# A change to a kernel

A Trainium2 kernel in raw Bass. Each change is traced through the code before it is run; then its result is given, and at the end why.

## The inputs

From the reference program:

~~~python
kernel_name = 'mk_decoder_preln_d2_seqx_r4_7f8960'
~~~

The reference program's inputs, by name, type and shape:

~~~text
x: float32 [16, 512, 256]
ctx_1024: float32 [16, 64, 256]
fside_BxSxS2_0: float32 [16, 512, 64]
mask_BxSxS2_bf1: bool [16, 512, 64]
mask_BxSxS2_ik1: int32 [16, 512, 64]
L0_attn_norm_w: float32 [256]
L0_attn_A_w: float32 [256, 256]
L0_attn_A_b: float32 [256]
L0_attn_B_w: float32 [256, 256]
L0_attn_C_w: float32 [256, 256]
L0_attn_D_w: float32 [256, 256]
L0_attn_out_w: float32 [256, 256]
L0_attn_out_b: float32 [256]
L0_xattn_Wq: float32 [256, 256]
L0_xattn_bq: float32 [256]
L0_xattn_Wk: float32 [256, 256]
L0_xattn_bk: float32 [256]
L0_xattn_Wv: float32 [256, 256]
L0_xattn_bv: float32 [256]
L0_xattn_Wo: float32 [256, 256]
L0_xattn_bo: float32 [256]
L0_ffn_W: float32 [256, 256]
L0_ffn_b: float32 [256]
L0_ffn_V_r: float32 [256, 32]
L0_ffn_C: float32 [256, 32]
L1_attn_W_ih: float32 [80, 256]
L1_attn_W_hh: float32 [80, 20]
L1_attn_b_ih: float32 [80]
L1_attn_b_hh: float32 [80]
L1_attn_W_mu: float32 [3, 20]
L1_attn_b_mu: float32 [3]
L1_attn_W_sig: float32 [1, 20]
L1_attn_b_sig: float32 [1]
L1_xattn_wq_k: float32 [256, 256]
L1_xattn_wq_b: float32 [256]
L1_xattn_wk_k: float32 [256, 256]
L1_xattn_wk_b: float32 [256]
L1_xattn_wv_k: float32 [256, 256]
L1_xattn_wv_b: float32 [256]
L1_xattn_wo_k: float32 [256, 256]
L1_xattn_wo_b: float32 [256]
L1_ffn_w_router: float32 [8, 256]
L1_ffn_w_fc: float32 [8, 128, 256]
L1_ffn_w_proj: float32 [8, 256, 128]
~~~

## The kernel

This version passes the check below. Parts that the changes do not touch are left out, as marked.

~~~python
from contextlib import ExitStack
import concourse.bass as bass
from concourse import mybir
ALU = mybir.AluOpType
ACT = mybir.ActivationFunctionType
F32 = mybir.dt.float32
BF16 = mybir.dt.bfloat16
I32 = mybir.dt.int32
AX_X = mybir.AxisListType.X
P = 128
B, S, D = 16, 512, 256
SK, H = 64, 16
GB = 4
NC_, NG = S // P, B // GB
NT = GB * P
NH = D // P
NP = H // 2
HD = D // H
PE_ = 20
NE = 8
STEPS = P // NG
EPS = 1e-5
FMAX = 3.3895313892515355e38
VW = 2 * HD + 2
LAYER0_UNITS = (12, 4)
T = NC_ * B * P
LOADS = (16 * (NE * NH + 1), 16 * (NE * NH + 2))
TILE_SLOTS, OUT_SLOTS = 10, 5
TILES = (40, 24, 16, 16)
FIRST_TILE = (0, 40, 64, 80, 96)
SETTLED = (2 * NG, 3 * NG, 3 * NG + 2, NC_ * NG)
STORED = (2 * B * P, 3 * B * P, (3 * B + B // 2) * P, T)
ROOM = (32, 16, 8, 8)
BASE = (0, 304, 464, 544)
ID_ROWS = 79872
def bodies(stage):
    return NG // 2 if stage < 2 or stage > NC_ else NG
def lane_unit(lane, stage, r):
    if stage < 2:
        return 0, stage, 2 * r + lane, 2 * stage + r, 2 * stage + r
    if stage == NC_ + 1:
        n = 3 * NG * lane + r
        return 1, NC_ - 1, 2 * r + 1 - lane, n, LAYER0_UNITS[lane] + n
    if lane == 0:
        return 0, stage, r, NG * (stage - 1) + r, NG * (stage - 1) + r
    return 1, stage - 2, r, NG * (stage - 2) + r, NG * (stage - 2) + LAYER0_UNITS[1] + r
def chunks_done(lane, c):
    return 2 * min(c + 1, 2) + (NG * max(c - 1, 0) if lane == 0 else 0)
def phase_of(q, c):
    return max(c - 1, 0) if c < NC_ - 1 else 2 + (q >= SETTLED[2])
def tiles_in(stage, r):
    phase = 0 if stage == NC_ else 3 if stage > NC_ + 1 else 1 + r
    return phase, TILES[phase] // (NG if phase == 0 else 1)
LANES = [[lane_unit(lane, stage, r) for stage in range(NC_ + 2) if lane or stage != NC_ for r in range(bodies(stage))]
         for lane in range(2)]
class LayerNorm:
    def __init__(self, lane, sb, sem):
        name, self.first = f"ln{lane}", LAYER0_UNITS[lane]
        self.stats, self.mv = sb(f"{name}_stats", [P, GB, 6]), sb(f"{name}_mv", [P, GB, 2])
        self.ve, self.rstd = sb(f"{name}_ve", [P, 2, GB]), sb(f"{name}_rstd", [P, 2, GB])
        self.tmp = sb(f"{name}_tmp", [P, 4, GB])
        self.shift = sb(f"{name}_shift", [P, GB])
        self.offset = sem(f"{name}_offset")
        self.small, self.inv = sem(f"{name}_small"), sem(f"{name}_inv")
        self.normed_act, self.normed_dve = sem(f"{name}_normed_act"), sem(f"{name}_normed_dve")
        self.turned, self.landed = sem(f"{name}_turned"), sem(f"{name}_landed")
    def before(self, layer, n, k):
        return 4 * n + k if layer == 0 else 4 * self.first + 2 * n + k - 4
    def before_small(self, layer, n, k):
        return 26 * n + (0, 11, 16, 21)[k] if layer == 0 else 26 * self.first + 10 * n + 5 * (k - 4)
    def before_roots(self, layer, n, k):
        return 5 * n + (0, 2, 3, 4)[k] if layer == 0 else 5 * self.first + 3 * n + k - 4
class Scan:
    def __init__(self, lane, sem):
        self.x_load, self.base_ready, self.p_ready = sem(f"x_load{lane}"), sem(f"base_ready{lane}"), sem(f"p_ready{lane}")
        self.t_act, self.u_ready = sem(f"t_act{lane}"), sem(f"u_ready{lane}")
        self.s_small = sem(f"s_small{lane}")
        self.g_ready, self.projected, self.x_ready = sem(f"g_ready{lane}"), sem(f"projected{lane}"), sem(f"x_ready{lane}")
        self.f_base = sem(f"f_base{lane}")
        self.xg_ready = sem(f"xg_ready{lane}")
        self.x3_store, self.xln_store = sem(f"x3_store{lane}"), sem(f"xln_store{lane}")
class Position:
    def __init__(self, lane, sb, sem):
        name = f"pos{lane}"
        self.x3_load, self.x5_store = sem(f"{name}_x3_load"), sem(f"{name}_x5_store")
        self.history = [sem(f"{name}_history{i}") for i in range(2)]
        self.acted, self.masked, self.turned = sem(f"{name}_acted"), sem(f"{name}_masked"), sem(f"{name}_turned")
        self.landed, self.context = sem(f"{name}_landed"), sem(f"{name}_context")
        self.root, self.x4 = sem(f"{name}_root"), sem(f"{name}_x4")
        self.squares, self.nrm = sb(f"{name}_squares", [P, GB]), sb(f"{name}_nrm", [P, 2, GB])
class Attention:
    def __init__(self, name, sem):
        self.turns, self.lands = sem(f"{name}_turns"), sem(f"{name}_lands")
        self.scores, self.top = sem(f"{name}_scores"), sem(f"{name}_top")
        self.exped, self.summed = sem(f"{name}_exped"), sem(f"{name}_summed")
        self.gated, self.turned, self.exT = sem(f"{name}_gated"), sem(f"{name}_turned"), sem(f"{name}_exT")
        self.pv, self.inv, self.o = sem(f"{name}_pv"), sem(f"{name}_inv"), sem(f"{name}_o")
        self.base, self.done, self.v_load = sem(f"{name}_base"), sem(f"{name}_done"), sem(f"{name}_v_load")
        self.m_load, self.neg = sem(f"{name}_m_load"), sem(f"{name}_neg")
class Tiles:
    def __init__(self, name, sb):
        self.xres, self.xnat = sb(f"{name}_xres", [P, GB, D]), sb(f"{name}_xnat", [P, GB, D])
        self.xT, self.qT = sb(f"{name}_xT", [P, NH, NT]), sb(f"{name}_qT", [P, NH, NT])
        self.kbd = sb(f"{name}_kbd", [P, GB, NH, NE, SK])
        self.vg = sb(f"{name}_vg", [P, GB, NP * VW])
        self.scratch = sb(f"{name}_scratch", [P, 3 * NH * GB * (P + 1)])
        self.ex = [self.scratch[:, i * H * SK:(i + 1) * H * SK].rearrange("p (a k) -> p a k", a=H) for i in range(2)]
        self.exT = self.scratch[:, 2 * H * SK:3 * H * SK].rearrange("p (j a t) -> p j a t", j=2, a=4)
        self.mx, self.sums, self.rs = sb(f"{name}_mx", [P, 4, NE]), sb(f"{name}_sums", [P, 4, NE]), sb(f"{name}_rs", [P, 4, NE])
        self.neg = sb(f"{name}_neg", [P, GB, SK], BF16)
def positive(value):
    return not (isinstance(value, int) and value <= 0)
def norm_steps(k, after, rms=False):
    steps = [("dve", "stat", 2 * k + h, 1.2, after[h:h + 1]) for h in range(2)]
    steps += [("pool", "root", k, 1.0, [("stat", 2 * k + 1)])]
    if rms:
        steps += [("dve", "rms", 0, 1.2, [("root", k)]), ("pool", "root", 9, 1.0, [("rms", 0)])]
    steps += [("dve", "offset", k, 0.35 if rms else 0.2, [("root", 9 if rms else k)])]
    steps += [("act", "norm", 2 * k, 1.2, [("offset", k)]), ("dve", "norm", 2 * k + 1, 1.0, [("offset", k)])]
    steps += [("pe", "turn", 2 * k + h, 0.45, [("norm", 2 * k + h)]) for h in range(2)]
    steps += [("act", "land", 2 * k + h, 0.6, [("turn", 2 * k + 1)]) for h in range(2)]
    return steps
def attention_steps(l, k, one_bank=True):
    steps = [("pe", "query", h, 1.7, [("land", 2 * k + 1)]) for h in range(2)]
    steps += [("act", "qland", h, 0.7, [("query", h)]) for h in range(2)]
    steps += [("dve", "neg", 0, 0.3, [])]
    for u in range(2 * GB):
# ... lines 128 to 145 left out
def layer0_steps():
    steps = norm_steps(0, [], rms=True)
    steps += [("act", "base", 0, 2.4, [("rms", 0)]), ("pool", "brow", 0, 2.3, [("base", 0)]),
              ("sp", "loadx", 0, 0.1, [("base", 0), ("norm", 1)]), ("dve", "carryin", 0, 0.3, [])]
    before = [[], [], [], [("tanh", 0)], [("u", 0)], [("tanh", 1)], [("tanh", 2)], [("tanh", 3)]]
    for m in range(NH):
        for j in range(4):
            steps += [("pe", "product", 4 * m + j, 1.7, [("land", 1)] + before[4 * m + j])]
            if j != 1:
                steps += [("act", "tanh", 3 * m + max(j - 1, 0), 0.6, [("product", 4 * m + j)])]
        steps += [("dve", "u", m, 0.7, [("tanh", 3 * m), ("product", 4 * m + 1)]), ("dve", "a", m, 0.45, [("tanh", 3 * m + 1)])]
    steps += [("dve", "scan", 0, 2.3, [("a", 1), ("u", 1), ("carryin", 0)]), ("dve", "gated", 0, 1.6, [("scan", 0), ("tanh", 5)])]
    steps += [("pe", "out", h, 1.75, [("gated", 0)]) for h in range(2)]
# ... lines 159 to 162 left out
    steps += [("pool", "frow", 0, 2.3, [("norm", 5)])]
    steps += [("pe", "ffn", h, 1.75, [("land", 5)]) for h in range(2)]
    steps += [("dve", "x3", h, 0.7, [("ffn", h), ("frow", 0)]) for h in range(2)]
    steps += norm_steps(3, [("x3", 0), ("x3", 1)])
    steps += [("sp", "store", 0, 0.1, [("norm", 7)]),
              ("pe", "gatein", 0, 1.7, [("land", 7)]), ("act", "gatein", 1, 0.6, [("gatein", 0)])]
    return steps
def row_steps():
    steps = [("pe", "rows", i, 1.3, []) for i in range(NG)]
    steps += [("dve", "rows", 5, 1.0, [("rows", 3)]), ("act", "rows", 4, 0.25, [("rows", 5)]), ("pe", "rows", 6, 0.4, [("rows", 4)]),
              ("act", "rows", 7, 0.3, [("rows", 6)]), ("dve", "rows", 8, 0.45, [("rows", 7)]), ("pe", "rows", 9, 0.3, [("rows", 8)]),
              ("dve", "rows", 10, 0.6, [("rows", 9), ("rows", 4)])]
    return steps
def layer1_steps(c, rows, one_bank, behind=None):
# ... lines 177 to 196 left out
    steps += [("sp", "store", 0, 0.1, [("norm", 11)])]
    steps += [("pe", "router", 0, 2.4, [("land", 11)] + ([(behind, "slot", 0)] if behind is not None else [])), ("dve", "router", 1, 0.4, [("router", 0)]),
              ("act", "router", 2, 0.15, [("router", 1)]), ("dve", "router", 3, 0.5, [("router", 2)]),
              ("pe", "rank", 0, 0.4, [("router", 3)]), ("dve", "slot", 0, 1.4, [("rank", 0)]), ("pool", "ids", 0, 4.0, [("slot", 0)])]
# ... lines 201 to 213 left out
            ("act", "mland", k, 0.38, [("mturn", k), ("mhidden", k - 2)]),
            ("pe", "mhidden", k, 0.5, [("mland", k), ("mleaky", k - 1)]),
            ("act", "mrelu", k, 0.28, [("mhidden", k), ("msquare", k - 1)]),
            ("dve", "mleaky", k, 0.3, [("mrelu", k)]),
            ("act", "msquare", k, 0.3, [("mleaky", k), ("mexpert", k - 2)]),
            ("pe", "mexpert", k, 0.5, [("msquare", k), ("madd", k - 1)]),
            ("dve", "madd", k, 0.42, [("mexpert", k), ("mscatter", k - OUT_SLOTS)]),
            ("pool", "mscatter", k, 1.3, [("madd", k)])]
    return steps
def lstm_steps(count):
    steps = [("pool", "slots", k, 0.55, [("gates", 8 * k - 13)]) for k in range(count // 8)]
    for s in range(count):
        steps += [("pe", "gates", s, 0.34, [("state", s - 1), ("slots", s // 8)]), ("act", "tanh", s, 0.37, [("gates", s)]),
                  ("dve", "cell", s, 0.5, [("tanh", s)]), ("act", "tcell", s, 0.15, [("cell", s)]),
                  ("dve", "state", s, 0.17 if s % 8 < 7 else 0.6, [("tcell", s)])]
    return steps
HOPS = {"pe": 0.15, "act": 0.08, "dve": 0.08, "pool": 0.1, "sp": 0.2, "dma": 7.0, "clock": 0.0}
PACE = {0: (4.0, 0.4), 1: (16.0, 0.6), 2: (4.0, 0.3), 3: (0.0, 0.4), 4: (-18.0, 0.35), 5: (22.0, 0.4), 6: (0.0, 0.4)}
HALVED = ("product", "query", "out", "proj", "ffn", "gated", "base")
TILE_EVERY = (8.5, 4.5, 6.5, 0.5)
TILE_LAG = (0.5, 3.0, 8.0, 0.1)
IDLE, FILL, WARM = 0.3, 0.9, (0, 1, 2, 3, 4, 6)
def planned(stage, rows):
    spreads = range(72, 152, 8) if 1 <= stage <= NC_ else (0,)
    return min((planned_at(stage, rows, spread, window) for spread in spreads for window in (0.2, PACE[stage][1])), key=lambda plan: plan[0])[1]
def planned_at(stage, rows, spread, window):
    recurrence, lead = P // bodies(stage), PACE[stage][0]
    streams = {0: layer0_steps() if stage < NC_ else [], 2: lstm_steps(recurrence) if 1 <= stage <= NC_ else []}
    if stage < 2:
        streams[1] = layer0_steps()
    elif stage <= NC_:
        streams[1] = layer1_steps(stage - 2, rows, True)
    elif stage == NC_ + 1:
        streams[1] = layer1_steps(NC_ - 1, rows, True)
        streams[0] = layer1_steps(NC_ - 1, False, True, behind=1)
    if stage >= NC_:
        phase, count = tiles_in(stage, 0 if rows else 1)
        streams[3] = expert_steps(count, TILE_EVERY[phase], stage == NC_ + 1, TILE_LAG[phase])
    steps, after, last = {}, {}, {}
    for stream, found in streams.items():
        for engine, family, index, takes, needs in found:
            needs = [(stream, x[0], 2 * x[1] + 1 if x[0] in HALVED else x[1]) if len(x) == 2 else x for x in needs if x[-1] >= 0]
            halves = 2 if family in HALVED else 1
            for index in range(halves * index, halves * index + halves):
                key = (stream, family, index)
                if (stream, engine, family) in last:
                    needs = needs + [last[stream, engine, family]]
                last[stream, engine, family] = key
                steps[key] = (engine, takes / halves, needs)
    for key, (engine, takes, needs) in list(steps.items()):
        if key[1] in ("square",) and (1, "rows", 10) in steps:
            needs = [x for x in needs if x[1] != "rows"] + [(1, "rows", 10)]
        elif key[1] == "square":
            needs = [x for x in needs if x[1] != "rows"]
        steps[key] = (engine, takes, needs)
    for key, (_, _, needs) in steps.items():
        for x in needs:
            after.setdefault(x, []).append(key)
    rest = {}
    def remaining(key):
        if key not in rest:
            rest[key] = steps[key][1] + HOPS[steps[key][0]] + max([remaining(x) for x in after.get(key, [])], default=0.0)
        return rest[key]
    start, end, free, order = {}, {}, {}, []
    waiting = set(steps)
    while waiting:
        best = None
        for key in waiting:
            engine, takes, needs = steps[key]
            if any(x in waiting for x in needs):
                continue
            ready = max([end[x] + (HOPS[steps[x][0]] if steps[x][0] != engine else 0.1) for x in needs], default=0.0)
            rank = remaining(key) + lead * key[0]
            if key[0] == 2:
                ready = max(ready, spread * key[2] / recurrence) if key[1] == "gates" else ready
                rank += 1000.0
            elif key[0] == 3:
                rank -= 60.0
            begin = max(ready, free.get(engine, 0.0))
            offer = (round(begin / window), -rank, begin, key)
            if best is None or offer < best:
                best = offer
        key = best[3]
        engine, takes, _ = steps[key]
        start[key], end[key] = best[2], best[2] + takes
        free[engine] = end[key]
        waiting.remove(key)
        if engine not in ("dma", "clock"):
            order.append((engine, *key))
    kept, last = [], 0.0
    for who, *key in order:
        key = tuple(key)
        if who == "pe":
            gap = start[key] - last
            if gap > IDLE and stage in WARM and (not rows or last > end[1, "wturn", 0]):
                kept += [("pe", 3, "warm", i) for i in range(int(gap * FILL / 0.22))]
            last = end[key]
        kept.append((who, *key))
    return max(end.values()), kept
PLANS = {(stage, rows): planned(stage, rows) for stage in range(NC_ + 3) for rows in (False, True)
         if 2 <= stage < NC_ + 2 or not rows}
def positions(lane, c, n):
    return sum(range(1, c + 1)) * NG + (c + 1) * (n - NG * c) if lane else NC_ * n
def histories(lane, i, c, n):
    even, odd = c // 2 + 1, (c + 1) // 2
    if lane == 0:
        return (even, odd)[i % 2] * n
    return (sum(k // 2 + 1 for k in range(c)) * NG + even * (n - NG * c), sum((k + 1) // 2 for k in range(c)) * NG + odd * (n - NG * c))[i % 2]
def unit_number(lane, c, g, n):
    return NG * c + g if c == NC_ - 1 else n
def settled_before(lane, c, g, n):
    if c < NC_ - 1:
        return n
    return (0 if g == 1 else 14) if lane == 0 else (12 if g == 0 else 13)
def run_stages(engine, name, step, lstm_step, expert_step, totals):
    def body(stage, r, rows=False):
        for who, stream, family, index in PLANS[stage, rows]:
            if who == name and stream == 2:
                c, per_body = stage - 1, P // bodies(stage)
                lstm_step(family, index, c, per_body * r, P * c + per_body * r, P * c // 8 + per_body // 8 * r)
            elif who == name and family == "warm":
                step(0, stage, family, index, 0, 0, 0, 0)
            elif who == name and stream == 3:
                phase, count = tiles_in(stage, r)
                expert_step(family, phase, FIRST_TILE[phase] + (count * r if phase == 0 else 0) + index, FIRST_TILE[phase] + index, r)
            elif who == name:
                layer, c, g, n, m = lane_unit(stream, stage, r)
                step(stream, layer, family, index, c, g, n, m)
    for stage in range(2):
        body(stage, 0)
# ... lines 344 to 357 left out
def decoder_program(nc, a, out):
    ctx = ExitStack()
    with ctx:
        def sb(name, shape, dt=F32):
            return ctx.enter_context(nc.sbuf_tensor(name, shape, dt))
        def ps(name, shape, dt=F32):
            return ctx.enter_context(nc.psum_tensor(name, shape, dt))
        def sem(name):
            return ctx.enter_context(nc.semaphore(name))
        x3_dram = nc.dram_tensor("x3_dram", [B, S, D], F32, kind="Internal").ap()
        xln_dram = nc.dram_tensor("xln_dram", [B, S, D], F32, kind="Internal").ap()
        k_dram = nc.dram_tensor("k_dram", [2, P, NH, B, SK], F32, kind="Internal").ap()
        v_dram = nc.dram_tensor("v_dram", [2, B, P, NP * VW], F32, kind="Internal").ap()
        id_dram = nc.dram_tensor("id_dram", [ID_ROWS, 2], I32, kind="Internal").ap()
        x5_dram = nc.dram_tensor("x5_dram", [NC_, B, P, 2 * D], F32, kind="Internal").ap()
# ... lines 373 to 378 left out
        held = sb("held", [1, 1 + TILE_SLOTS + OUT_SLOTS])
        before = sb("before", [P, P], BF16)
        every = sb("every", [P, P], BF16)
        first = [sb(f"first{i}", [P, NE], BF16) for i in range(4)]
# ... lines 383 to 391 left out
        wQ = [sb(f"wQ{l}", [P, NH, D]) for l in range(2)]
        wO = [sb(f"wO{l}", [P, NH, D]) for l in range(2)]
        wF = sb("wF", [P, NH, D])
        wih = sb("wih", [P, NH, 96])
        wcat = sb("wcat", [P, P])
# ... lines 397 to 408 left out
        R = sb("R", [P, B, 3 * P])
# ... lines 410 to 413 left out
        tiles = [Tiles(f"l{l}", sb) for l in range(2)]
# ... lines 415 to 457 left out
        KT = [tiles[l].scratch[:, 0:NH * B * SK].rearrange("p (h b k) -> p h b k", h=NH, b=B) for l in range(2)]
# ... lines 459 to 477 left out
        ln = [LayerNorm(lane, sb, sem) for lane in range(2)]
# ... lines 479 to 498 left out
        NLOAD = 0
# ... lines 500 to 531 left out
        NLOAD = 16 * (len(loads) + len(late_loads))
        block = ctx.enter_context(nc.Block())
        @block.sync
        def _(sp):
# ... lines 536 to 554 left out
            def load_x(lane, c, g, n):
                l0 = scans[lane]
                if n:
                    sp.wait_ge(l0.base_ready, n)
                    sp.wait_ge(ln[lane].normed_act, ln[lane].before(0, n, 0) - 3)
                    sp.wait_ge(ln[lane].normed_dve, ln[lane].before(0, n, 0) - 3)
                sp.dma_start(xin[lane], unit(a["x"], c, g)).then_inc(l0.x_load, 16)
            def load_context(lane, layer, c, g, m):
                t, w = at[lane], tiles[lane]
                if m:
                    sp.wait_ge(t.scores, 2 * GB * m)
                    sp.wait_ge(t.pv, 2 * GB * m)
                    sp.wait_ge(t.neg, m)
                    if layer == 1 and m > LAYER0_UNITS[lane]:
                        sp.wait_ge(t.gated, 2 * GB * (m - LAYER0_UNITS[lane]))
                sp.dma_start(w.vg[:, :, :], v_dram[layer, bass.ds(GB * g, GB), :, :].rearrange("b p n -> p b n")
# ... lines 571 to 580 left out
            def load_history(lane, i, c, g, n):
                used = positions(lane, c, n) + (i - 1 if i >= 2 else 0)
                for k in range(2):
                    sp.wait_ge(scans[k].xln_store, 16 * chunks_done(k, i))
                if lane == 1 and n == 0:
                    sp.wait_ge(scans[1].base_ready, LAYER0_UNITS[1])
                    sp.wait_ge(ln[1].normed_act, ln[1].before(1, 0, 4))
                    sp.wait_ge(ln[1].normed_dve, ln[1].before(1, 0, 4))
                if positive(used):
                    sp.wait_ge(po[lane].context, used)
                sp.dma_start(xln[lane][:, i % 2, :, :], unit(xln_dram, i, g)).then_inc(po[lane].history[i % 2], 16)
            def sp_step(lane, layer, family, index, c, g, n, m):
                l0 = scans[lane]
                later = LANES[lane][m + 1] if m + 1 < len(LANES[lane]) else None
                if family == "store" and layer == 0:
                    sp.wait_ge(ln[lane].normed_act, ln[lane].before(0, n, 4))
                    sp.wait_ge(ln[lane].normed_dve, ln[lane].before(0, n, 4))
                    sp.dma_start(unit(xln_dram, c, g), tiles[lane].xnat[:, :, :]).then_inc(l0.xln_store, 16)
                    sp.dma_start(unit(x3_dram, c, g), tiles[lane].xres[:, :, :]).then_inc(l0.x3_store, 16)
                elif family == "store":
                    sp.wait_ge(ln[lane].normed_act, ln[lane].before(1, n, 5) + 1)
                    sp.wait_ge(ln[lane].normed_dve, ln[lane].before(1, n, 5) + 1)
                    sp.dma_start(x5_dram[c, bass.ds(GB * g, GB), :, 0:D].rearrange("b t d -> t b d"), tiles[lane].xres[:, :, :]).then_inc(po[lane].x5_store, 16)
                    sp.dma_start(x5_dram[c, bass.ds(GB * g, GB), :, D:2 * D].rearrange("b t d -> t b d"), tiles[lane].xnat[:, :, :]).then_inc(po[lane].x5_store, 16)
                elif family == "loadx3":
# ... lines 606 to 609 left out
                    sp.dma_start(tiles[lane].xres[:, :, :], unit(x3_dram, c, g)).then_inc(po[lane].x3_load, 16)
                elif family == "history" and index < NC_:
                    load_history(lane, index, c, g, n)
                elif later is None:
                    return
                elif family == "loadx" and later[0] == 0:
                    load_x(lane, *later[1:4])
                elif family == "loadc":
# ... lines 618 to 637 left out
            for stage in range(NC_ + 3):
                for r in range(bodies(stage) if stage < NC_ + 2 else 1):
                    for who, lane, family, index in PLANS[stage, 2 <= stage < NC_ + 2 and r == 0]:
                        if who == "sp" and lane == 3:
                            phase, count = tiles_in(stage, r)
                            first_tile = FIRST_TILE[phase] + (count * r if phase == 0 else 0) + 2 * index
                            if first_tile == FIRST_TILE[phase]:
                                sp.wait_ge(table_small, 11 * (phase + 1))
                                sp.wait_ge(ids_store, 16 * GB * SETTLED[phase])
                                sp.wait_ge(po[1].x5_store, 32 * (8, 12, 13, 14)[phase])
                                if phase >= 2:
                                    sp.wait_ge(po[0].x5_store, 32 * (phase - 1))
                            load_experts(first_tile)
                        elif who == "sp":
                            layer, c, g, n, m = lane_unit(lane, stage, r)
                            sp_step(lane, layer, family, index, c, g, n, m)
            for i in range(OUT_SLOTS):
                sp.wait_ge(o_store[i], 16 * ((FIRST_TILE[-1] - i + OUT_SLOTS - 1) // OUT_SLOTS))
        @block.tensor
        def _(pe):
            pe.wait_ge(w_load, NLOAD)
            for h in range(NH):
                pe.matmul(banks[0][0][:, h * D:(h + 1) * D], once[0:32, 3, h * P:(h + 1) * P], once[0:32, 2, :],
                              start=True, stop=True)
            pe.matmul(banks[0][1], tri[0:1, :], posl[0:1, :, :].rearrange("p c t -> p (c t)"), start=True, stop=True)
            pe.transpose(banks[0][2][:, 0:P], tri[:, :], ident[:, :]).then_inc(prep_pe, 1)
            n = 0
            for l in range(2):
                for m in range(NH):
                    for j in range(2):
                        if n >= 2:
                            pe.wait_ge(prep_ev, n - 1)
                        for k in range(NH):
                            i = pe.matmul(banks[1][n % 2], kv_w[l][0][:, k, m * P:(m + 1) * P],
                                          ctxA[:, k, 8 * j:8 * j + 8, :].rearrange("p b k -> p (b k)"),
                                          start=(k == 0), stop=(k == NH - 1))
                        i.then_inc(prep_pe, 1)
                        n += 1
            pe.wait_ge(prep_ev, n)
            for l in range(2):
                for b in range(B):
                    v = l * B + b
                    if v >= 2:
                        pe.wait_ge(prep_v, 2 * v - 2)
                    for e in range(2):
                        for k in range(NH):
                            i = pe.matmul(banks[1][v % 2][64 * e:64 * e + 64, 0:D], ctxA[:, k, b, :], kv_w[l][1][:, k, :],
                                          start=(k == 0), stop=(k == NH - 1))
                    i.then_inc(prep_pe, 1)
            pe.wait_ge(prep_done, 1)
            def turn(l, h, src, done):
                for m in range(NH):
                    for b in (2 * h, 2 * h + 1):
                        i = pe.transpose(banks[l][m][:, b * P:(b + 1) * P], src[:, b, m * P:(m + 1) * P], ident[:, :])
                i.then_inc(done, 1)
            def project(l, b, x, w, done):
                for k in range(NH):
                    i = pe.matmul(pairs[l][:, b * D:(b + 1) * D], x[:, k, b * P:(b + 1) * P], w[:, k, :],
                                  start=(k == 0), stop=(k == NH - 1))
                if b % 2:
                    i.then_inc(done, 1)
            def attention_step(l, layer, family, i_, c, n, m):
                t, w = at[l], tiles[l]
                if family == "query":
                    half, k = divmod(i_, 2)
                    if i_ == 0:
                        pe.wait_ge(ln[l].landed, 2 * ln[l].before(layer, n, (1, 4)[layer]) + 2)
                    i = pe.matmul(banks[l][2 - half], wQ[layer][:, k, half * P:(half + 1) * P], w.xT[:, k, :],
                                  start=(k == 0), stop=(k == NH - 1))
                    if k:
                        i.then_inc(t.turns, 1)
                    return
                if family == "oturn":
                    pe.wait_ge(t.o, 2 * GB * m + GB * i_ + GB)
                    if i_ == 0:
                        pe.wait_ge(t.exped, 2 * GB * m + 2 * GB)
                    turn(l, i_, w.xnat, t.turns)
                    return
                if family == "proj":
                    pe.wait_ge(t.lands, 4 * m + 4)
                    project(l, i_, w.xT, wO[layer], t.turns)
                    return
                u, (b, j), N = i_, divmod(i_, 2), 2 * GB * m + i_
                if family == "score":
                    if u < 2:
                        pe.wait_ge(t.lands, 4 * m + u + 1)
                    else:
                        pe.wait_ge(t.exped, N - 1)
                    if u == 0:
                        pe.wait_ge(t.neg, m + 1)
                    pe.matmul(banks[l][j], same[:, :], w.neg[:, b:b + 1, :].broadcast_to([P, NE, SK]), start=True, stop=False)
                    if u == 0:
                        pe.wait_ge(t.m_load, LOADS[0] * n + LOADS[0] if layer == 0 else LOADS[0] * LAYER0_UNITS[l] + LOADS[1] * n + LOADS[1])
                    pe.matmul(banks[l][j], w.qT[:, j, b * P:(b + 1) * P],
                              w.kbd[:, b, j, :, :].rearrange("p a k -> p (a k)"), start=False, stop=True
                              ).then_inc(t.scores, 1)
                elif family == "pturn":
                    if layer == 0:
                        pe.wait_ge(t.exped, N + 1)
                    else:
                        pe.wait_ge(t.gated, 2 * GB * n + i_ + 1)
                    if u and one_bank(l, layer, c):
                        pe.wait_ge(t.o, N)
                    elif u:
                        pe.wait_ge(t.exT, N)
                    for p in range(4):
                        src = w.ex[b % 2][:, 8 * j + 2 * p:8 * j + 2 * p + 2, :].rearrange("p a k -> p (a k)")
                        i = pe.transpose(t_bank[l][:, p * P:(p + 1) * P], src, ident[:, :])
                    i.then_inc(t.turned, 1)
                elif family == "pv":
                    if u == 0:
                        pe.wait_ge(t.v_load, 16 * m + 16)
                    elif not one_bank(l, layer, c):
                        pe.wait_ge(t.o, N)
                    pe.wait_ge(t.exT, N + 1)
                    for p in range(4):
                        q = 4 * j + p
                        i = pe.matmul(o_of(l, layer, c)[:, q * VW:(q + 1) * VW], w.exT[:, j, p, :], w.vg[:, b, q * VW:(q + 1) * VW],
                                      start=True, stop=True)
                    i.then_inc(t.pv, 1)
            def pe_lstm(family, s, c, time, k, pieces):
                if s % 8 == 0:
                    pe.wait_ge(l_in, pieces + s // 8 + 1)
                pe.wait_ge(l_t, k + s + 1)
                pe.matmul(pg[:, 0:B], wcat[:, :], slots[:, s % STEPS, :], start=True, stop=True).then_inc(l_pe, 1)
            def pe_step(lane, layer, family, i_, c, g, n, m):
                l0 = scans[lane]
                if family in ("query", "score", "pturn", "pv", "oturn", "proj"):
                    attention_step(lane, layer, family, i_, c, n, m)
                elif family == "warm":
                    pe.matmul(banks[1][0] if layer > NC_ else px, warm[:, 0:P], warm[:, :], start=True, stop=True)
                elif family == "turn":
                    k, h = divmod(i_, 2)
                    pe.wait_ge(ln[lane].normed_dve if h else ln[lane].normed_act, ln[lane].before(layer, n, k) + 1)
                    turn(lane, h, tiles[lane].xnat, ln[lane].turned)
                elif family == "product":
                    i_, k = divmod(i_, 2)
                    half, j = divmod(i_, 4)
                    if k:
                        pass
                    elif i_ == 0:
                        pe.wait_ge(ln[lane].landed, 2 * ln[lane].before(0, n, 0) + 2)
                        if positive(n):
                            pe.wait_ge(l0.xg_ready, n)
                    elif i_ == 4:
                        pe.wait_ge(l0.u_ready, 2 * n + 1)
                    elif i_ >= 3:
                        pe.wait_ge(l0.t_act, 6 * n + max(i_ - 3, 1))
                    w = (wD, wB, wA, wC)[j]
                    bank = banks[lane][(0, 1, 2, 0, 1, 2, 0, 1)[i_]]
                    i = pe.matmul(bank, w[:, k, half * P:(half + 1) * P], tiles[lane].xT[:, k, :],
                                  start=(k == 0), stop=(k == NH - 1))
                    if k:
                        i.then_inc(l0.p_ready, 1)
                elif family == "out":
                    pe.wait_ge(l0.g_ready, n + 1)
                    project(lane, i_, tiles[lane].qT, wOut, l0.projected)
                elif family == "ffn":
                    pe.wait_ge(ln[lane].landed, 2 * ln[lane].before(0, n, 2) + 2)
                    project(lane, i_, tiles[lane].xT, wF, l0.projected)
                elif family == "gatein":
                    pe.wait_ge(ln[lane].landed, 2 * ln[lane].before(0, n, 3) + 2)
                    for k in range(NH):
                        i = pe.matmul(banks[lane][2][0:96, :], wih[:, k, :], tiles[lane].xT[:, k, :], start=(k == 0), stop=(k == NH - 1))
                    i.then_inc(l0.projected, 1)
                elif family == "rows" and i_ < NG:
                    if i_ == 0:
                        pe.wait_ge(l_out, 4 * NG * (c + 1))
                        pe.wait_ge(at[1].o, 2 * GB * (LAYER0_UNITS[1] + NG * c))
                        if c:
                            pe.wait_ge(z_small, 7 * c)
                        if c >= 2:
                            pe.wait_ge(table_small, 11 * (c - 2) + 1)
                    for b in range(GB * i_, GB * i_ + GB):
                        i = pe.matmul(z_rows[:, b, :], R[:, b, (c % 3) * P:(c % 3 + 1) * P], wms[:, 0:P:32], start=True, stop=True)
                    if i_ == NG - 1:
                        i.then_inc(z_pe, 1)
                elif family == "rows" and i_ == 6:
                    pe.wait_ge(z_small, 7 * c + 3)
                    pe.wait_ge(z_exp, c + 1)
                    pe.transpose(decay_t, decay[:, :], ident[:, :])
                    pe.transpose(drive_t, drive[:, 0, :], ident[:, :]).then_inc(z_pe, 1)
                elif family == "rows":
                    pe.wait_ge(z_small, 7 * c + 4)
                    pe.transpose(mu_p, muT[c % 2][:, :], ident[0:B, 0:B]).then_inc(z_pe, 1)
                elif family == "wturn":
                    if i_ == 0:
                        pe.wait_ge(rank_small, 5 * settled_before(lane, c, g, n))
                        if lane == 0 and g == 1:
                            pe.wait_ge(m_added, FIRST_TILE[1])
                    else:
                        pe.wait_ge(po[lane].landed, positions(lane, c, n) + i_)
                    if i_ == c:
                        pe.wait_ge(po[lane].masked, n + 1)
                    elif i_ == 0:
                        pe.wait_ge(po[lane].acted, 12 * n + 8)
                    for b in range(GB):
                        i = pe.transpose(t_bank[lane][:, b * P:(b + 1) * P], wexp[lane][:, b * (c + 1) * P + i_ * P:b * (c + 1) * P + (i_ + 1) * P], ident[:, :])
                    i.then_inc(po[lane].turned, 1)
                elif family == "ctx":
                    pe.wait_ge(po[lane].landed, positions(lane, c, n) + i_ + 1)
                    pe.wait_ge(po[lane].history[i_ % 2], 16 * (histories(lane, i_, c, n) + i_ // 2 + 1))
                    for b in range(GB):
                        i = pe.matmul(pairs[lane][:, b * D:(b + 1) * D], wT[lane][i_ % 2][:, b * P:(b + 1) * P], xln[lane][:, i_ % 2, b, :],
                                      start=(i_ == 0 and b % 2 == 0), stop=(i_ == c), skip_group_check=True)
                    i.then_inc(po[lane].context, 1)
                elif family == "router" and i_ == 0:
                    pe.wait_ge(ln[lane].landed, 2 * ln[lane].before(1, n, 5) + 2)
                    for b in range(GB):
                        for k in range(NH):
                            i = pe.matmul(t_bank[lane][:, b * NE:(b + 1) * NE], tiles[lane].xT[:, k, b * P:(b + 1) * P], wR[:, k, :],
                                          start=(k == 0), stop=(k == NH - 1))
                    i.then_inc(r_pe, 1)
                elif family == "rank":
# ... lines 852 to 857 left out
                    wide = lambda v: v.rearrange("p (o e) -> p o e", o=1).broadcast_to([P, GB, NE])
                    pe.matmul(ranks, before[:, :], chosen[:, :, :], start=True, stop=False, skip_group_check=True)
                    pe.matmul(ranks, every[:, :], wide(counts[:, :]), start=False, stop=False, skip_group_check=True)
                    for b in range(GB - 1):
# ... lines 862 to 865 left out
            def pe_totals(phase):
                pe.wait_ge(counts_done, SETTLED[phase] + phase)
                if phase >= 2:
                    pe.wait_ge(m_added, FIRST_TILE[phase])
                pe.matmul(total_row, every[:, :], counts[:, :], start=True, stop=True).then_inc(rank_pe, 1)
                if phase == 2:
                    pe.wait_ge(table_small, 11 * phase + 1)
            def pe_expert(family, phase, q, k, r):
                s = k % TILE_SLOTS
                turns = q // TILE_SLOTS if isinstance(q, int) else r
                if family == "mturn":
                    pe.wait_ge(m_take, q + 1)
                    pe.wait_ge(m_rows[s // 2], 32 * turns + 32)
                    if positive(q):
                        pe.wait_ge(m_landed, q)
# ... lines 881 to 902 left out
        def _(act):
# ... lines 904 to 914 left out
            def act_lstm(family, s, c, time, k, pieces):
                if family == "tanh":
                    act.wait_ge(l_pe, k + s + 1)
                    act.activation(gates[:, :], pg[0:96, 0:B], ACT.Tanh).then_inc(l_tanh, 1)
                    act.activation(gate_in, pg[96:96 + PE_, 0:B], ACT.Tanh).then_inc(l_tanh, 1)
                else:
                    act.wait_ge(l_c, k + s + 1)
                    act.activation(tcell, cell, ACT.Tanh, scale=0.5).then_inc(l_tc, 1)
            def act_step(lane, layer, family, i_, c, g, n, m):
                t, w, l0 = at[lane], tiles[lane], scans[lane]
                if family == "norm":
                    k, h = divmod(i_, 2)
                    s = ln[lane]
                    act.wait_ge(s.offset, s.before(layer, n, k) + 1)
                    if k == 0 and positive(n):
                        act.wait_ge(l0.xln_store, 16 * n)
                        act.wait_ge(s.turned, 2 * s.before(0, n, 0))
                    src, scale = (w.xres, s.rstd[:, 0, :]) if k else (xin[lane], s.tmp[:, 1, :])
                    for b in (0, 1):
# ... lines 934 to 936 left out
                elif family == "base":
                    s = ln[lane]
                    if i_ == 0:
                        if positive(n):
# ... lines 941 to 947 left out
                elif family == "land":
                    k, h = divmod(i_, 2)
                    if h == 0:
                        act.wait_ge(ln[lane].turned, 2 * ln[lane].before(layer, n, k) + 2)
                    act.activation(w.xT[:, h, :], banks[lane][h], ACT.Identity).then_inc(ln[lane].landed, 1)
                elif family == "oland":
                    if i_ == 0:
                        act.wait_ge(t.turns, 6 * m + 4)
                    act.activation(w.xT[:, i_, :], banks[lane][i_], ACT.Identity).then_inc(t.lands, 1)
                elif family == "qland":
                    act.wait_ge(t.turns, 6 * m + i_ + 1)
                    act.activation(w.qT[:, i_, :], banks[lane][2 - i_], ACT.Identity,
                                   bias=biasQ[layer][:, i_:i_ + 1], scale=-0.25).then_inc(t.lands, 1)
                elif family == "exp":
                    u, e = divmod(i_, 4)
# ... lines 963 to 989 left out
                elif family == "gatein":
                    act.wait_ge(l0.projected, 5 * n + 5)
                    if c == 3:
                        act.wait_ge(z_pe, 1)
# ... lines 994 to 1029 left out
                elif family == "wland":
# ... lines 1031 to 1034 left out
                    elif i_ >= 2:
                        act.wait_ge(p.context, positions(lane, c, n) + i_ - 1)
                    act.activation(wT[lane][i_ % 2], t_bank[lane], ACT.Identity).then_inc(p.landed, 1)
                elif family == "router":
                    act.wait_ge(r_small, 4 * unit_number(lane, c, g, n) + 2)
# ... lines 1040 to 1056 left out
        def _(dve):
# ... lines 1058 to 1145 left out
            def statistics(s, h, small, src):
                for b in (2 * h, 2 * h + 1):
                    i = dve.bn_stats(s.stats[:, b, :], src[:, b, :])
                i.then_inc(s.small, 1)
                dve.wait_ge(s.small, small + 2 * h + 1)
                dve.memset(s.tmp[:, 0, h:h + 1], 0.0)
                for b in (2 * h, 2 * h + 1):
                    i = dve.bn_aggr(s.mv[:, b, :], s.stats[:, b, :])
                i.then_inc(s.small, 1)
                if h:
                    dve.wait_ge(s.small, small + 4)
                    dve.tensor_scalar(s.ve[:, 0, :], s.mv[:, :, 1], EPS, None, ALU.add).then_inc(s.small, 1)
            def rms(s, small, roots):
                dve.wait_ge(s.inv, roots + 1)
                dve.tensor_tensor(s.tmp[:, 0, :], s.rstd[:, 0, :], s.rstd[:, 0, :], ALU.mult).then_inc(s.small, 1)
                dve.wait_ge(s.small, small + 6)
                dve.tensor_tensor(s.tmp[:, 1, :], s.tmp[:, 0, :], s.mv[:, :, 1], ALU.mult).then_inc(s.small, 1)
                dve.wait_ge(s.small, small + 7)
                dve.tensor_scalar(s.ve[:, 1, :], s.tmp[:, 1, :], EPS, None, ALU.add).then_inc(s.small, 1)
                dve.scalar_tensor_tensor(s.tmp[:, 2, :], s.mv[:, :, 0], -1.0, s.rstd[:, 0, :], ALU.mult, ALU.mult).then_inc(s.small, 1)
                dve.tensor_scalar(s.tmp[:, 0, :], s.rstd[:, 0, :], 1.0, None, ALU.add).then_inc(s.small, 1)
            def offset(s, scale):
                dve.scalar_tensor_tensor(s.shift[:, :], s.mv[:, :, 0], -1.0, scale, ALU.mult, ALU.mult).then_inc(s.offset, 1)
            def add_product(l, h, done):
                x = tiles[l].xres[:, 2 * h:2 * h + 2, :]
                dve.tensor_tensor(x, banks[l][h].rearrange("p (b d) -> p b d", b=2), x, ALU.add).then_inc(done, 1)
            def attention_step(l, layer, family, i_, c, n, m):
                t, w = at[l], tiles[l]
# ... lines 1174 to 1206 left out
                elif family == "add":
                    dve.wait_ge(t.turns, 6 * m + i_ + 5)
                    if i_ == 0:
                        dve.wait_ge(t.base, m + 1)
                    add_product(l, i_, t.done)
            def dve_step(lane, layer, family, i_, c, g, n, m):
# ... lines 1213 to 1215 left out
                elif family == "stat":
# ... lines 1217 to 1222 left out
                    else:
# ... lines 1224 to 1227 left out
                        else:
                            dve.wait_ge(at[lane].done, 2 * m + h + 1)
                        statistics(s, h, small, w.xres)
                elif family == "rms":
                    rms(s, s.before_small(0, n, 0), s.before_roots(0, n, 0))
                elif family == "norm":
                    k, h = divmod(i_, 2)
                    dve.wait_ge(s.offset, s.before(layer, n, k) + 1)
                    if k == 0 and positive(n):
                        dve.wait_ge(l0.xln_store, 16 * n)
                        dve.wait_ge(s.turned, 2 * s.before(0, n, 0))
                    src, scale = (w.xres, s.rstd[:, 0, :]) if k else (xin[lane], s.tmp[:, 1, :])
                    for b in (2, 3):
# ... lines 1241 to 1284 left out
                elif family == "x1":
                    dve.wait_ge(l0.projected, 5 * n + i_ + 1)
                    if i_ == 0:
                        dve.wait_ge(l0.f_base, 2 * n + 1)
                    add_product(lane, i_, l0.x_ready)
                elif family == "x3":
                    dve.wait_ge(l0.projected, 5 * n + i_ + 3)
                    if i_ == 0:
                        dve.wait_ge(l0.f_base, 2 * n + 2)
# ... lines 1294 to 1380 left out
            def dve_expert(family, phase, q, k, r):
                written = q // OUT_SLOTS if isinstance(q, int) else 2 * r + k // OUT_SLOTS
                if family == "mleaky":
                    dve.wait_ge(m_acted, 2 * q + 1)
                    dve.tensor_tensor(xh[k % 2][:, :], x_hidden(phase), xh[k % 2][:, :], ALU.add).then_inc(m_leaked, 1)
                    return
                dve.wait_ge(m_expert, q + 1)
                if positive(q - OUT_SLOTS + 1):
                    dve.wait_ge(m_give, q - OUT_SLOTS + 1)
                    dve.wait_ge(o_store[k % OUT_SLOTS], 16 * written)
                dve.tensor_tensor(xy[k % OUT_SLOTS][:, :], x_out(phase), xg[k % TILE_SLOTS][:, 0:D], ALU.add).then_inc(m_added, 1)
            def position_rows(part, c):
                done = 7 * c
                if part == 5:
# ... lines 1395 to 1397 left out
                    dve.tensor_scalar(drive[:, 0, :], z_rows[:, :, 2], 0.0, tcol[:, 0, c:c + 1], ALU.max, ALU.mult).then_inc(z_small, 1)
                    dve.wait_ge(z_small, done + 2)
                    dve.tensor_tensor(drive[:, 0, :], drive[:, 0, :], drive[:, 1, :], ALU.add).then_inc(z_small, 1)
                elif part == 8:
# ... lines 1402 to 1404 left out
                else:
                    dve.wait_ge(z_exp, c + 1)
                    dve.tensor_scalar(spread[:, 1, :], spread[:, 0, :], 1.0, 0.5 ** 0.5, ALU.add, ALU.mult).then_inc(z_small, 1)
                    dve.wait_ge(z_small, done + 5)
                    dve.wait_ge(z_pe, 3 * c + 3)
                    if c:
# ... lines 1411 to 1436 left out
        def _(pool):
            pool.wait_ge(prep_done, 1)
            def add_row(l, row, done):
                w = tiles[l]
                pool.tensor_tensor(w.xres[:, :, :], w.xres[:, :, :],
                                   row[:, :].rearrange("p (o d) -> p o d", o=1).broadcast_to([P, GB, D]),
                                   ALU.add).then_inc(done, 1)
            def pool_lstm(family, i_, c, time, k, pieces):
                if i_ == 0:
                    for lane in range(2):
                        pool.wait_ge(scans[lane].xg_ready, chunks_done(lane, c))
                if positive(k - 24 + 8 * i_):
                    pool.wait_ge(l_pe, k - 24 + 8 * i_)
                at_ = 8 * (i_ % (STEPS // 8))
                pool.tensor_copy(slots[0:96, at_:at_ + 8, :],
                                 R[0:96, :, bass.ds((c % 3) * P + time + 8 * i_, 8)].rearrange("p b t -> p t b")
                                 ).then_inc(l_in, 1)
            def pool_step(lane, layer, family, i_, c, g, n, m):
                t, w, l0, s = at[lane], tiles[lane], scans[lane], ln[lane]
                b, j = divmod(i_, 2)
                N = 2 * GB * m + i_
                if family == "root":
# ... lines 1459 to 1464 left out
                    else:
                        pool.wait_ge(s.small, s.before_small(layer, n, i_) + 5)
                        if i_ == 0 and positive(n):
                            pool.wait_ge(s.normed_act, s.before(0, n, 0))
                            pool.wait_ge(s.normed_dve, s.before(0, n, 0))
                        pool.tensor_tensor(s.rstd[:, 0, :], s.ve[:, 0, :], neghalf[:, :], ALU.pow).then_inc(s.inv, 1)
                elif family == "brow":
                    pool.wait_ge(l0.base_ready, n + 1)
                    add_row(lane, rowOut, l0.f_base)
                elif family == "frow":
                    pool.wait_ge(s.normed_act, s.before(0, n, 3))
                    pool.wait_ge(s.normed_dve, s.before(0, n, 3))
                    add_row(lane, rowF, l0.f_base)
                elif family == "orow":
# ... lines 1479 to 1484 left out
                elif family == "ids":
                    q = unit_number(lane, c, g, n)
                    pool.wait_ge(rank_small, 5 * q + 5)
                    if isinstance(q, int) and q == 0:
                        pool.wait_ge(k_store, 64)
                    pool.tensor_tensor(held[:, 0:1], neghalf[0:1, 0:1], neghalf[0:1, 1:2], ALU.mult).then_inc(ln[lane].inv, 1)
                    for b in range(GB):
                        pool.indirect_dma_start(id_dram, bass.IndirectOffsetOnAxis(ap=slot_i[:, b:b + 1], axis=0), tok[:, b, :],
# ... lines 1493 to 1501 left out
            def pool_expert(family, phase, q, k, r):
                s = k % TILE_SLOTS
                turns = q // TILE_SLOTS if isinstance(q, int) else r
                if family == "mgather":
                    if positive(q - TILE_SLOTS + 1):
                        pool.wait_ge(m_added, q - TILE_SLOTS + 1)
                    pool.wait_ge(m_in[s // 2], 96 * turns + 96)
                    pool.tensor_tensor(held[:, 1 + s:2 + s], neghalf[0:1, 0:1], neghalf[0:1, 1:2], ALU.mult).then_inc(m_take, 1)
                    stored = STORED[phase]
# ... lines 1511 to 1518 left out
def _constants():
# ... lines 1520 to 1530 left out
    return {
        "c_ident": np.eye(P, dtype=np.float32), "c_tri": (p[:, None] <= p[None, :]).astype(np.float32),
        "c_headmask": (p[:, None] // HD == np.arange(NE)[None, :]).astype(np.float32),
        "c_rank": np.tile(np.arange(NE, 0, -1, dtype=np.float32), (P, 1)),
# ... lines 1535 to 1537 left out
def kernel(**inputs):
# ... lines 1539 to 1570 left out
    for name, v in data.items():
        v = _np.ascontiguousarray(v)
        arrays[f"in_{name}"] = v
        args[name] = nc.dram_tensor(f"in_{name}", v.shape, _mybir.dt.from_np(v.dtype), kind="ExternalInput").ap()
    out = nc.dram_tensor("out_0", (B, S, D), F32, kind="ExternalOutput").ap()
# ... lines 1576 to 1579 left out
~~~

## The check

Each version is built for the chip and then run in the instruction-level simulator with its race detector on. The run must end, and the outputs must be finite and agree with the reference within bounds. A version can fail by a data race, a semaphore race, a deadlock, NaN or inf, wrong values, a read of memory that it has not written, or a refusal by the build. The simulator fills memory that was never written with NaN and refuses most reads of bytes that still belong to an earlier tile.

## Change 1, to the kernel above

~~~diff
--- before.py
+++ after.py
@@ -256,6 +256,8 @@
             halves = 2 if family in HALVED else 1
             for index in range(halves * index, halves * index + halves):
                 key = (stream, family, index)
+                if family in ("product", "query") and index % 2 == 0:
+                    needs = [(x[0], "land", x[2] - 1) if x[1] == "land" else x for x in needs]
                 if (stream, engine, family) in last:
                     needs = needs + [last[stream, engine, family]]
                 last[stream, engine, family] = key
@@ -690,8 +692,10 @@
                     for b in (2 * h, 2 * h + 1):
                         i = pe.transpose(banks[l][m][:, b * P:(b + 1) * P], src[:, b, m * P:(m + 1) * P], ident[:, :])
                 i.then_inc(done, 1)
-            def project(l, b, x, w, done):
+            def project(l, b, x, w, done, landed=None, before=0):
                 for k in range(NH):
+                    if b == 0 and landed is not None:
+                        pe.wait_ge(landed, before + k + 1)
                     i = pe.matmul(pairs[l][:, b * D:(b + 1) * D], x[:, k, b * P:(b + 1) * P], w[:, k, :],
                                   start=(k == 0), stop=(k == NH - 1))
                 if b % 2:
@@ -700,8 +704,8 @@
                 t, w = at[l], tiles[l]
                 if family == "query":
                     half, k = divmod(i_, 2)
-                    if i_ == 0:
-                        pe.wait_ge(ln[l].landed, 2 * ln[l].before(layer, n, (1, 4)[layer]) + 2)
+                    if i_ < 2:
+                        pe.wait_ge(ln[l].landed, 2 * ln[l].before(layer, n, (1, 4)[layer]) + 1 + k)
                     i = pe.matmul(banks[l][2 - half], wQ[layer][:, k, half * P:(half + 1) * P], w.xT[:, k, :],
                                   start=(k == 0), stop=(k == NH - 1))
                     if k:
@@ -714,8 +718,7 @@
                     turn(l, i_, w.xnat, t.turns)
                     return
                 if family == "proj":
-                    pe.wait_ge(t.lands, 4 * m + 4)
-                    project(l, i_, w.xT, wO[layer], t.turns)
+                    project(l, i_, w.xT, wO[layer], t.turns, t.lands, 4 * m + 2)
                     return
                 u, (b, j), N = i_, divmod(i_, 2), 2 * GB * m + i_
                 if family == "score":
@@ -773,10 +776,12 @@
                 elif family == "product":
                     i_, k = divmod(i_, 2)
                     half, j = divmod(i_, 4)
-                    if k:
+                    if k and i_ == 0:
+                        pe.wait_ge(ln[lane].landed, 2 * ln[lane].before(0, n, 0) + 2)
+                    elif k:
                         pass
                     elif i_ == 0:
-                        pe.wait_ge(ln[lane].landed, 2 * ln[lane].before(0, n, 0) + 2)
+                        pe.wait_ge(ln[lane].landed, 2 * ln[lane].before(0, n, 0) + 1)
                         if positive(n):
                             pe.wait_ge(l0.xg_ready, n)
                     elif i_ == 4:
@@ -793,11 +798,10 @@
                     pe.wait_ge(l0.g_ready, n + 1)
                     project(lane, i_, tiles[lane].qT, wOut, l0.projected)
                 elif family == "ffn":
-                    pe.wait_ge(ln[lane].landed, 2 * ln[lane].before(0, n, 2) + 2)
-                    project(lane, i_, tiles[lane].xT, wF, l0.projected)
+                    project(lane, i_, tiles[lane].xT, wF, l0.projected, ln[lane].landed, 2 * ln[lane].before(0, n, 2))
                 elif family == "gatein":
-                    pe.wait_ge(ln[lane].landed, 2 * ln[lane].before(0, n, 3) + 2)
                     for k in range(NH):
+                        pe.wait_ge(ln[lane].landed, 2 * ln[lane].before(0, n, 3) + 1 + k)
                         i = pe.matmul(banks[lane][2][0:96, :], wih[:, k, :], tiles[lane].xT[:, k, :], start=(k == 0), stop=(k == NH - 1))
                     i.then_inc(l0.projected, 1)
                 elif family == "rows" and i_ < NG:
~~~

### Trace

1. The diff, in order.
- `planned_at`: for "product" and "query" with an even index, a need on "land" is renumbered from 2k+1 to 2k. This touches `PLANS`, and so every engine's order.
- `project`: gains `landed`/`before`. At `b == 0` it waits `before + k + 1` before each k matmul into `pairs[l]`.
- "query": `i_` 0 waits landed +1 and `i_` 1 waits landed +2. It was +2 at `i_` 0.
- "proj": the wait `t.lands >= 4m+4` becomes 4m+3 at k=0 and 4m+4 at k=1.
- "product": half 0 waits landed +1 and half 1 waits +2.
- "ffn": the same split on `landed`, through `project`.
- "gatein": a wait inside the k loop, +1 then +2.

2. Data side of "product". "land" runs `act.activation(w.xT[:, h, :], banks[lane][h], ...)` with `.then_inc(landed, 1)`, so landed +1 means `xT[:, 0]` is written and `banks[lane][0]` is read. Product 0 with k=0 reads `xT[:, 0, :]` and writes `banks[lane][0]`. Land 1 still reads `banks[lane][1]`, a different bank. Product 0 with k=1 reads `xT[:, 1, :]` after +2. Product 1 writes bank 1, later in PE order than the +2 wait. No PSUM conflict here.

3. "query". `i_` 0 writes `banks[l][2]` (half 0) and reads `xT[:, 0]`, after +1. `i_` 1 waits +2. `i_` 2 writes `banks[l][1]`, behind that wait. Land 1's read of bank 1 is finished by then, so this closes.

4. "proj". `t.lands` rises by 4 per m: "qland" twice and "oland" twice. With before = 4m+2, k=0 waits 4m+3 (oland 0) and k=1 waits 4m+4 (oland 1). For b=0 the output is columns 0:256 of `pairs[l]`. The definition of `pairs` is left out; if it spans banks 0 and 1, this is bank 0, already read by oland 0. Columns in bank 1 (b=2,3) come behind the 4m+4 wait. "ffn" has before = 2*before(0,n,2), giving +1 and +2, with the same banks. "gatein" writes `banks[lane][2]`, which no land reads. The counts agree with the old totals.

5. The out call `project(lane, i_, tiles[lane].qT, wOut, l0.projected)` keeps `landed=None`, so no wait is added. Its `l0.g_ready` wait remains.

6. Planner hunk. Does only the even half get the weaker need? The loop is `for index in range(halves * index, halves * index + halves)`, and `needs` is rebound inside it. Product 0, index 0: needs [("land",1)] becomes [("land",0)]. Index 1: the `if` is not taken, but `needs` is still the rebound list, so it becomes [("land",0), product 0]. The second half therefore has no planned need on land 1. The same holds for every product, because each row starts with `[("land", 1)]`, and for all four query halves with land 2k+1.

7. The code needs what the plan has lost: `if k and i_ == 0: pe.wait_ge(ln[lane].landed, ... + 2)`. PE stops at product half 1 until ACT runs land 1. The plan may now put on ACT, ahead of land 1, a step that itself needs product half 1 or any later PE step. That would be a cycle.

8. What priority does land 1 have? `remaining(key)` takes the maximum over `after`. No product needs land 1 any more. Among the printed needs, its successor is the next land in the chain `last[stream, engine, family]`, which sits behind a whole later LayerNorm. Its rank thus falls below tanh 0, which leads through u, scan, gated, out and the next norm. It also falls below "base", which leads through brow and the later steps. Before the change, land 1 led directly into product 0 and ranked near the top.

9. Does the greedy choice hide this? With an idle ACT, land 1 begins right after land 0 and wins by its earlier begin. It loses only when ACT is contested, since equal begins go to the higher rank. Stage 0 runs two `layer0_steps()` streams on one ACT, with a lead of 4.0 for lane 1.
By hand, with lane 1's land 0 ending at t:
- Product halves 0 and 1 (0.85 each) run from about t+0.1 to t+1.9. Tanh 0 is ready near t+2.0.
- ACT may still hold lane 0's two base halves (1.2 each) and lane 0's land 0 (0.6).
- Base outranks land 1 by roughly the 2.4 + 2.3 of base and brow, plus x1 and the stat/root/norm/turn chain. That is about 10 against the lead of 4.
- The three steps take ACT to t+3.0. Tanh 0 is then ready and outranks land 1, so tanh 0 is placed first.

10. In that order ACT stands at tanh 0, whose planned need is ("product", 1). The exact `act_step` tanh wait is left out, but tanh consumes the product's bank, and PE signals it with `i.then_inc(l0.p_ready, 1)` only after k=1. PE stands at product half 1, waiting for landed +2. Land 1 lies behind tanh 0 on ACT, whose queue is strict FIFO by the Trainium skill's TensorE page. Neither engine moves.

11. Is the step 9 timing certain? The base steps might fill an earlier gap, because base needs only rms while norm also waits for root 9 and offset. For one lane alone, one base half fits there. With two lanes, the other lane's norms compete for the same gap, so at least one base half is likely to slip. The exact plan cannot be finished on paper.

12. Other places offer the same cycle. In stages 1 to 4 the LSTM's "gates" (PE) and "tanh" (ACT) carry rank +1000. ACT also serves the exps and norms of the other lane. If a low-ranked land 1 or land 2k+1 is held back past an LSTM tanh whose gates matmul sits behind product or query half 1 on PE, the same circle closes. Five stages of PLANS, both rows variants and two lanes give many chances, and one is enough. `planned` takes the plan with the shortest modelled time, and that model lacks the edge, so it does not steer away from such plans.

13. Weighing. The new semaphore thresholds and banks hold in steps 2 to 5, so neither a race nor stale data shows. The riskiest item is the rebound `needs`, which drops land 2k+1 from the plan while PE still waits for it. It fails only if some plan delays that land behind a dependent step. Its lowered rank on a crowded ACT makes this likely, already in stage 0. The forecast is a deadlock between PE and ACT.

Verdict before the run: it deadlocks (chance of passing: 22 in 100).

### Result

The version deadlocked.

~~~text
DeadlockException: Deadlock detected!
simulate(): machine quiescent with 58 timeline(s) still parked — deadlock:
  core 0 I-13387: parked on SemWait { wait: SyncWait { sync_type: semaphore, id: 174, ant_name: Some("p_ready1"), wait_mode: sem_ge_imm, wait_value: Some(1), wait_reg: None }, receive_overhead_ns: 8 }
  core 0 I-19845: parked on SemWait { wait: SyncWait { sync_type: semaphore, id: 174, ant_name: Some("p_ready1"), wait_mode: sem_ge_imm, wait_value: Some(2), wait_reg: None }, receive_overhead_ns: 11 }
  core 0 I-213: parked on SemWait { wait: SyncWait { sync_type: semaphore, id: 160, ant_name: Some("base_ready0"), wait_mode: sem_ge_imm, wait_value: Some(1), wait_reg: None }, receive_overhead_ns: 0 }
[cut]
~~~

## Trying a fix

Steps 6, 7 and 10 found it: the rebound `needs` drops land 1 from the odd product half. The unmet `p_ready1` waits for 1 and 2 say lane 1's product 0 never finished `k=1`; `base_ready0` at 1 is likely starved behind it.

~~~diff
--- before.py
+++ after.py
@@ -257,10 +257,11 @@
             for index in range(halves * index, halves * index + halves):
                 key = (stream, family, index)
-                if family in ("product", "query") and index % 2 == 0:
-                    needs = [(x[0], "land", x[2] - 1) if x[1] == "land" else x for x in needs]
                 if (stream, engine, family) in last:
                     needs = needs + [last[stream, engine, family]]
                 last[stream, engine, family] = key
-                steps[key] = (engine, takes / halves, needs)
+                wanted = needs
+                if family in ("product", "query") and index % 2 == 0:
+                    wanted = [(x[0], "land", x[2] - 1) if x[1] == "land" else x for x in needs]
+                steps[key] = (engine, takes / halves, wanted)
     for key, (engine, takes, needs) in list(steps.items()):
         if key[1] in ("square",) and (1, "rows", 10) in steps:
~~~

The even half keeps its weaker planned need, while the odd half again needs land 2k+1, so no plan can put that land behind a tanh or exp that depends on the half. The code's waits and the plan then agree. The risk is that the new plans differ from the original ones and may expose an ordering that the model lacks, or a bank use in left-out lines. The thresholds and printed banks hold, so a pass is likely. Chance of passing: 80 in 100.

The patched version passed the check.

The run confirms that the odd half's planned land need was the missing edge. That cures the fault: the even half keeps its weaker need, every split wait stays, and no part of the change is given up. That `base_ready0` was starved behind the same stop is a guess at left-out lines, which the pass does not prove. No run tested the split waits one by one, and the patched version was not run on a chip. The printed lines show no other place to mend.

## Why change 1 failed

The deciding rule comes from the code: PE and ACT each run their steps in the planned order, so those orders and the emitted waits together must close no circle. A wait that the planned needs imply cannot close one; a wait on a step of the same body that they do not imply is safe only where the chosen order happens to allow it. Before the change both halves of a product or query carried the need on land 2k+1, and PE's single wait for a land, at `i_ == 0`, asked for no later land than that.

A chip would hang too (not run): the Trainium skill's TensorE page gives ScalarE a strict FIFO queue and completes matmuls in program order.

The trace in hindsight. The forecast was right. Step 6 decided it, with the rebound `needs`, and steps 7 and 10 gave the correct circle.

Step 9 is likely false for this run in "The three steps take ACT to t+3.0", which places both lane 0 base halves before lane 1's tanh 0. `base_ready0` never reached 1, so at least one base half was probably still behind the stopped tanh; the lines that raise that semaphore are left out.

Step 12 is false in "Five stages of PLANS, both rows variants". Stages 0 to 5, six of them, hold product or query steps, and only stages 2 to 5 have both variants.

The tanh wait in step 10 and the x1 part of the chain in step 9 rested on left-out lines. The result settles the doubt of step 11: a failing order exists, already in stage 0. The LSTM route of step 12 was not reached. The patched version passed with the split waits untouched, which agrees with steps 2 to 5.

To carry over. When a hand-written planner orders engine queues and a wait is split into halves, check that each half's planned needs still imply the wait it emits, and look for a list rebound inside the loop that makes the halves.
